# A change to a kernel

A Trainium2 kernel in raw Bass. Each change is traced through the code before it is run; then its result is given, and at the end why.

## The inputs

From the reference program:

~~~python
kernel_name = 'mk_gnn_ffn_d1_gnn_r8_b8a4d5'
~~~

The reference program's inputs, by name, type and shape:

~~~text
x: float32 [1250, 768]
src: int32 [41250]
dst: int32 [41250]
L0_gnn_W1: float32 [768, 768]
L0_gnn_att_src1: float32 [768]
L0_gnn_att_dst1: float32 [768]
L0_gnn_b1: float32 [768]
L0_gnn_W2: float32 [768, 768]
L0_gnn_att_src2: float32 [768]
L0_gnn_att_dst2: float32 [768]
L0_gnn_b2: float32 [768]
L0_ffn_Wqkv: float32 [768, 2304]
L0_ffn_Wproj: float32 [768, 768]
L0_ffn_Wrouter: float32 [768, 8]
L0_ffn_W1: float32 [8, 768, 384]
L0_ffn_W2: float32 [8, 384, 768]
L0_ffn_ln1_g: float32 [768]
L0_ffn_ln1_b: float32 [768]
L0_ffn_ln2_g: float32 [768]
L0_ffn_ln2_b: float32 [768]
~~~

## The kernel

This version passes the check below. Parts that the changes do not touch are left out, as marked.

~~~python
import numpy as np
import concourse.bass as bass
from concourse import mybir
from contextlib import ExitStack
N = 1250
P = 125
T = N // P
D = 768
KD = D // 128
HALF = D // 2
EDGES = 41250
H = 12
HD = D // H
NE = 8
FF = 384
KF = FF // 128
EPS = 1e-5
SLOPE = 0.2
FAR = 1e30
CHUNKS = [(0, 418), (418, 416), (834, 416)]
GQ = 250
NG = N // GQ
UNITS = NG * T // 2
RING = 5
LAG = 3
BANK = 512
# ... lines 27 to 33 stand in the diff
class Order:
    def __init__(self, eng, sem):
        self.eng, self.sem, self.base, self.turn, self.n = eng, sem, 0, 0, 0
    def did(self, ins):
        ins.then_inc(self.sem, 1)
        self.n += 1
    def wait(self):
        self.eng.wait_ge(self.sem, self.turn + (self.base + self.n))
    def loop(self, i, per):
        self.base, self.n, self.turn, self.per = self.base + self.n, 0, i * per, per
    def end(self, turns):
        assert self.n == self.per, (self.n, self.per)
        self.base, self.n, self.turn = self.base + turns * self.per, 0, 0
def build(nc, x, src, dst, gw1, gas1, gad1, gb1, gw2, gas2, gad2, gb2,
          wqkv, wproj, wrouter, w1, w2, ln1g, ln1b, ln2g, ln2b, out):
    f32, f32r, bf16, f16 = mybir.dt.float32, mybir.dt.float32r, mybir.dt.bfloat16, mybir.dt.float16
    i32, u32, u16 = mybir.dt.int32, mybir.dt.uint32, mybir.dt.uint16
    ALU, ACT, AX = mybir.AluOpType, mybir.ActivationFunctionType, mybir.AxisListType
    size = {f32: 4, f32r: 4, bf16: 2, f16: 2, i32: 4, u32: 4, u16: 2}
    ds = bass.ds
    hid_d = nc.dram_tensor("hid_d", (N, D), f32).ap()
    x1_d = nc.dram_tensor("x1_d", (N, D), f32).ap()
    xa_d = nc.dram_tensor("xa_d", (N, D), f32).ap()
    xn_d = nc.dram_tensor("xn_d", (N, D), f32).ap()
    base = (nc.sbuf_base + 63) // 64 * 64
    top = [0]
    def put(name, shape, dt, at=None):
        n = int(np.prod(shape[1:])) * size[dt]
        n = (n + 31) // 32 * 32
        if at is None:
            at = top[0]
            top[0] += n
        put.end = at + n
        assert base + put.end <= nc.sbuf_usable_end, (name, put.end)
        return nc.alloc_sbuf_tensor_at(name, shape, dt, offset=base + at)
    ident = put("ident", [128, 128], f32)
    ones = put("ones", [P, P], f32)
    flag = put("flag", [1, 2], i32)
# ... lines 72 to 78 left out
    lnc = put("lnc", [P, T, 6], f32)
    mcol = put("mcol", [P, 2, T], f32)
    gate = put("gate", [P, T, NE], f32)
    FREE = top[0]
    att = put("att", [P, 2, D], f32)
    brow = put("brow", [P, D], f32)
    WAT = top[0]
    whi = put("whi", [128, KD, D], f32r)
    wlo = put("wlo", [128, KD, D], f32r)
    hhi = put("hhi", [P, T, D], f32r)
    HLO = top[0]
    hlo = put("hlo", [P, T, D], f32r)
    xall = put("xall", [P, T, D], f32, at=HLO)
    cnt = put("cnt", [P, T, N], u16)
    far = put("far", [P, T, N], bf16)
    esb = put("esb", [P, N], f32)
    LAT = top[0]
    lg2 = put("lg2", [P, 2, N], f32)
    cand = put("cand", [P, N], bf16)
    tin = put("tin", [P, 2, D], f32)
    wst = put("wst", [128, 2, D], f32)
    PTAT = top[0]
    pthi = put("pthi", [P, 2, N], f32r)
    ptlo = put("ptlo", [P, 2, N], f32r)
    txhi = put("txhi", [128, 2, D - 18], f32r, at=PTAT)
    txlo = put("txlo", [128, 2, D - 18], f32r, at=put.end)
    xres = put("xres", [P, 2, D], f32, at=WAT)
    xab = put("xab", [P, 2, D], f32, at=put.end)
# ... lines 107 to 113 stand in the diff
    eraw = put("eraw", [128, 2, 3, 128], i32, at=put.end)
    efl = put("efl", [128, 2, 3, 128], f32, at=put.end)
    lohi = put("lohi", [128, 2, ECOLS], f32, at=put.end)
    viol = put("viol", [128, 4], f32, at=put.end)
    GRAPH_TOP = top[0]
    XT = FREE
    xthi = put("xthi", [128, KD, N], f32r, at=XT)
    xtlo = put("xtlo", [128, KD, N], f32r, at=put.end)
    VAT = put.end
    val = put("val", [P, H // 2, T, 128], f32, at=VAT)
    HEADS = put.end
    outt = put("outt", [128, H // 2, T * 128], f32, at=VAT)
    qst = put("qst", [128, 2, N], f32r, at=HEADS)
    q2 = put("q2", [128, 2, N], f32r, at=put.end)
    kst = put("kst", [128, 2, N], f32r, at=put.end)
    k2 = put("k2", [128, 2, N], f32r, at=put.end)
    raw = put("raw", [128, 2, N], f32, at=put.end)
    wqhi = put("wqhi", [128, 2, KD, 128], f32r, at=put.end)
    wqlo = put("wqlo", [128, 2, KD, 128], f32r, at=put.end)
    wqst = put("wqst", [128, 2, KD, 128], f32, at=put.end)
    prob = put("prob", [P, 3, 2 * GQ], f32, at=put.end)
    prhi = put("prhi", [P, RING, 2 * GQ], f32r, at=put.end)
    prlo = put("prlo", [P, RING, 2 * GQ], f32r, at=put.end)
    vhi = put("vhi", [P, 2, T, 128], f32r, at=put.end)
    vlo = put("vlo", [P, 2, T, HD], f32r, at=put.end)
# ... lines 139 to 182 left out
    with ctx:
        ps = ctx.enter_context(nc.psum_tensor("ps", [128, 8 * BANK], f32))
        sems = {}
        def sem(name):
            if name not in sems:
                sems[name] = ctx.enter_context(nc.semaphore(name))
            return sems[name]
        def bank(b, rows=128, cols=BANK):
            return ps[0:rows, b * BANK:b * BANK + cols]
        def two(b, rows, cols):
            return ps[0:rows, b * BANK:(b + 2) * BANK].rearrange("p (a c) -> p a c", a=2)[:, :, 0:cols]
# ... lines 194 to 196 left out
        def alone(eng):
            eng.sem_inc(sem("passed"), 1)
# ... lines 199 to 208 left out
        def load_split_sp(sp, n, dram, stage):
            for k in range(KD):
                if k >= 2:
                    sp.wait_ge(sem("w_lo"), KD * n + k - 1)
                sp.dma_start(stage[:, k % 2, :], dram[k * 128:(k + 1) * 128, :]).then_inc(sem(f"w_in{k % 2}"), 16)
        def split_act(act, n, stage, hi, chunks=range(KD)):
            for k in chunks:
                act.wait_ge(sem(f"w_in{k % 2}"), 16 * (KD // 2 * n + k // 2 + 1))
                act.activation(hi[:, k, :], stage[:, k % 2, :], ACT.Copy).then_inc(sem("w_hi"), 1)
# ... lines 218 to 222 left out
        def gemm_pe(pe, n, source, ready, hi, lo, whi_, wlo_):
# ... lines 224 to 243 left out
            with pe.Fori(0, T // 2 - 1) as i:
# ... lines 245 to 251 left out
        def gemm_hi(act, n, hi, t, u):
            act.wait_ge(sem("tile_raw"), t + (T * n + 3))
            act.wait_ge(sem("tile_y"), t + (T * n + 1))
            act.activation(halves(hi[:, u, :]), two(2 * u, 128, 3 * P), ACT.Copy).then_inc(sem("tile_hi"), 1)
# ... lines 256 to 259 left out
        def ring_sp(sp, n, dram, ring):
            with sp.Fori(0, T // 2) as i:
# ... lines 262 to 265 left out
        def scores_dve(dve, n, i, u):
# ... lines 267 to 271 left out
            for a, col in ((0, es), (1, ed)):
                dve.scalar_tensor_tensor(halves(lg2[:, a, 0:D]), y, 1.0, halves(att[:, a, :]), ALU.mult, ALU.mult,
# ... lines 274 to 277 left out
        def scores_act(act, n, i, u):
            t = 2 * i + u
            act.wait_ge(sem("tile_y"), t + (T * n + 3))
            act.activation(halves(hhi[:, ds(t, 1), :].rearrange("p o d -> p (o d)")), two(4 + 2 * u, P, HALF), ACT.Copy)\
                .then_inc(sem("tile_yhi"), 1)
        def h_phase_dve(dve, n):
            gemm_lo(dve, n, txhi, txlo, 0, 0)
            with dve.Fori(0, T // 2 - 1) as i:
# ... lines 286 to 292 left out
        def h_phase_act(act, n, row=None):
# ... lines 294 to 297 left out
            with act.Fori(0, T // 2 - 1) as i:
# ... lines 299 to 307 left out
        def diag_dve(dve, n):
            dve.wait_ge(sem("tile_yfree"), T * (n + 1) + 2)
            dve.tensor_scalar(ed02[:, :], ed[:, :], SLOPE, None, ALU.mult)
            dve.tensor_tensor(lg2[:, 0, :].rearrange("p (t c) -> p t c", t=T),
                              ident[0:P, 0:P].rearrange("p (o c) -> p o c", o=1).broadcast_to([P, T, P]),
                              es[:, :].rearrange("p (t o) -> p t o", o=1).broadcast_to([P, T, P]), ALU.mult)\
                .then_inc(sem("agg_diag"), 1)
        def agg_pe(pe, n):
# ... lines 316 to 336 left out
            with pe.Fori(0, T // 2 - 1) as i:
# ... lines 338 to 344 left out
        def agg_pool(pool, n, extra=None):
            pool.wait_ge(sem("agg_esb"), 2 * n + 2)
            def candidates(t):
                pool.wait_ge(sem("agg_maxed"), t + (T * n + 1))
                alone(pool)
                pool.tensor_tensor(cand[:, :], esb[:, :], far[:, ds(t, 1), :].rearrange("p o n -> p (o n)"),
                                   ALU.subtract).then_inc(sem("agg_cand"), 1)
            with pool.Fori(0, T - 4) as t:
# ... lines 353 to 357 left out
            if extra:
                with pool.Fori(0, (T - 4) // 2) as i:
                    for v in range(2):
                        extra(2 * i + (4 + v), v)
        def agg_steps(eng, step, order=None, per=0):
            for k in range(3):
                step(k, k)
            with eng.Fori(0, (T - 6) // 2) as i:
# ... lines 366 to 373 left out
        def agg_act(act, n, extra=None):
            act.wait_ge(sem("agg_esb_raw"), n + 1)
            act.activation(halves(esb[:, 0:1000]), two(0, P, 500), ACT.Copy).then_inc(sem("agg_esb"), 1)
            act.activation(esb[:, 1000:N], bank(2, P, 250), ACT.Copy).then_inc(sem("agg_esb"), 1)
            act.wait_ge(sem("agg_esb"), 2 * n + 2)
            def sloped(t, u):
                act.wait_ge(sem("agg_raw"), t + (T * n + 1))
                act.activation(lg2[:, u, :], esb[:, :], ACT.Identity, scale=SLOPE, bias=ed02[:, ds(t, 1)])\
                    .then_inc(sem("agg_sl"), 1)
            def exponential(t, u):
                act.wait_ge(sem("agg_l"), t + (T * n + 1))
                act.activation(lg2[:, u, :], lg2[:, u, :], ACT.Exp, bias=zsum[:, u, 0:1]).then_inc(sem("agg_e"), 1)
            def higher(t, u):
                act.wait_ge(sem("agg_raw"), t + (T * n + 3))
                act.wait_ge(sem("agg_sum"), t + (T * n + 1))
                act.activation(halves(pthi[:, u, 0:1000]), two(0, P, 500), ACT.Copy).then_inc(sem("agg_hi"), 1)
                act.activation(pthi[:, u, 1000:N], bank(2, P, 250), ACT.Copy).then_inc(sem("agg_hi"), 1)
# ... lines 391 to 404 left out
        def agg_dve(dve, order, n, per, before, finish, after):
            def maximum(t, u):
# ... lines 407 to 410 left out
                order.did(dve.tensor_scalar(zsum[:, u, 3:4], zsum[:, u, 2:3], ed[:, ds(t, 1)], -1.0, ALU.add, ALU.mult))
                order.wait()
                dve.scalar_tensor_tensor(zsum[:, u, 0:1], zsum[:, u, 3:4], SLOPE, zsum[:, u, 3:4], ALU.mult, ALU.min)\
                    .then_inc(sem("agg_m"), 1)
            def leaky(t, u):
                dve.wait_ge(sem("agg_sl"), t + (T * n + 1))
                dve.wait_ge(sem("agg_m"), t + (T * n + 1))
                dve.scalar_tensor_tensor(lg2[:, u, :], esb[:, :], ed[:, ds(t, 1)], lg2[:, u, :], ALU.add, ALU.max)\
                    .then_inc(sem("agg_l"), 1)
            def weigh(t, u):
                dve.wait_ge(sem("agg_e"), t + (T * n + 1))
                dve.scalar_tensor_tensor(lg2[:, u, :], lg2[:, u, :], 1.0,
                                         cnt[:, ds(t, 1), :].rearrange("p o n -> p (o n)"), ALU.mult, ALU.mult,
# ... lines 424 to 460 left out
        MAXIMA_AT, SET_M_AT, SPLIT_AT, SET_K_AT, SET_Q_AT, SPLIT_QK_AT = 22, 23, 2, 3, 7, 9
        def place(e, j):
# ... lines 463 to 466 left out
        def wait_lo(eng, p, e, j):
# ... lines 468 to 470 left out
            count = sum(by_pool(k) == pool for k in range(n + 1)) - sum(by_pool(k) == pool for k in range(n + 1, 0))
            eng.wait_ge(sem("pr_lo_pool" if pool else "pr_lo"), each * p + (count + 3))
        def attention_pe(pe):
# ... lines 474 to 509 left out
            def scores(p, e, j):
                g, kp = j // 5, j % 5
                b, ago = place(e, j)
# ... lines 513 to 571 left out
            with pe.Fori(0, H // 2 - 1) as p:
                pair(p, False)
            pair(H // 2 - 1, True)
        def attention_act(act):
            def split_qk(p):
# ... lines 577 to 579 left out
                act.activation(wqhi[:, :, :, :].rearrange("p m k c -> p (m k c)"),
                               wqst[:, :, :, :].rearrange("p m k c -> p (m k c)"), ACT.Copy).then_inc(sem("wq_hi"), 1)
            def set_raw(p, chunks=range(6)):
                if not isinstance(p, int) and chunks[0] == 0:
                    act.wait_ge(sem("qk_split"), 2 * p)
                for j in chunks:
# ... lines 586 to 588 left out
                    act.activation(raw[:, m, at:at + n], bank(c, 128, n), ACT.Copy).then_inc(sem("raw_set"), 1)
            def set_k(p, e):
# ... lines 591 to 593 left out
                act.activation(kst[64 - r:128 - r, e, :], raw[r:r + 64, 1, :], ACT.Copy).then_inc(sem("kst_set"), 1)
            def set_q(p, e):
                r = 64 * e
                act.activation(q2[r:r + 64, e, :], qst[r:r + 64, e, :].bitcast(f32), ACT.Copy).then_inc(sem("q2_set"), 1)
            def set_m(p, e):
                r = 64 * (1 - e)
                act.wait_ge(sem("m_raw"), 2 * p + e + 1)
                act.activation(halves(q2[r:r + 1, e, 0:1000]), two(0, 1, 500), ACT.Copy).then_inc(sem("m_set"), 1)
                act.activation(q2[r:r + 1, e, 1000:N], bank(2, 1, 250), ACT.Copy).then_inc(sem("m_set"), 1)
            def exps(p, e, between):
                for j in range(UNITS):
# ... lines 605 to 607 left out
                    act.activation(prhi[:, n % RING, :], bank(3 + n % 3, P, 2 * GQ), ACT.Exp, scale=float(HD) ** -0.5)
                    wait_lo(act, p, e, j - place(e, j)[1])
                    act.activation(prob[:, n % 3, :], bank(3 + n % 3, P, 2 * GQ), ACT.Exp, scale=float(HD) ** -0.5)\
# ... lines 611 to 613 left out
            def pair(p, last):
                steps = {SET_K_AT: lambda: set_k(p, 1), SET_Q_AT: lambda: set_q(p, 1), SET_M_AT: lambda: set_m(p, 1)}
                more = {}
                if not last:
                    steps[SPLIT_QK_AT] = lambda: split_qk(p + 1)
                    more = {LAG - 1: lambda: set_raw(p + 1, (5,)), SET_K_AT: lambda: set_k(p + 1, 0),
                            SET_Q_AT: lambda: set_q(p + 1, 0), SET_M_AT: lambda: set_m(p + 1, 0)}
                else:
                    for k in range(KD):
                        (steps, more)[k // 3][5 * (k % 3) + 9] = lambda k=k: split_act(act, 3, wpst, wphi, (k,))
                exps(p, 0, steps)
# ... lines 625 to 633 left out
            with act.Fori(0, H // 2 - 1) as p:
                pair(p, False)
            pair(H // 2 - 1, True)
        def lower(eng, p, e, j, done):
            n = UNITS * e + j
            eng.wait_ge(sem("exp"), PAIR * p + (n + 1 + 3))
            if done == "pr_lo_pool":
                alone(eng)
            eng.tensor_tensor(prlo[:, n % RING, :], prob[:, n % 3, :], prhi[:, n % RING, :].bitcast(f32), ALU.subtract)\
                .then_inc(sem(done), 1)
        def attention_dve(dve, order):
# ... lines 645 to 667 left out
            def outputs(p, e, g):
# ... lines 669 to 675 left out
                dve.tensor_tensor(outt[64 * e:64 * e + HD, ds(p, 1), g * GQ:(g + 1) * GQ].rearrange("c o q -> c (o q)"),
                                  ps[0:HD, b:b + GQ], rz[:, slot, :], ALU.mult).then_inc(sem("o_row"), 1)
# ... lines 678 to 698 left out
            with dve.Fori(0, H // 2 - 1) as p:
# ... lines 700 to 703 left out
        def experts_pe(pe):
# ... lines 705 to 714 left out
                        last.then_inc(sem("hid"), 1)
                pe.wait_ge(sem("w2_lo"), e + 2)
                for t in range(T):
                    u = t % 2
                    c = next(c for c, (at, n) in enumerate(CHUNKS) if (t + 1) * P <= at + n)
                    pe.wait_ge(sem("ht"), 9 * e + KF * (c + 1))
                    pe.wait_ge(sem("added"), T * e + (t + 1))
                    for h in range(2):
                        for f in range(KF):
                            last = three(pe, bank(3 + 2 * u + h, P, HALF), hthi[:, f, t * P:(t + 1) * P],
                                         htlo[:, f, t * P:(t + 1) * P], w2hi[:, f, h * HALF:(h + 1) * HALF],
                                         w2lo[:, f, h * HALF:(h + 1) * HALF], f == 0, f == KF - 1)
                    last.then_inc(sem("ey"), 1)
            with pe.Fori(0, NE) as e:
                expert(e)
        block = ctx.enter_context(nc.Block())
        x_t = x.rearrange("(t p) d -> p t d", p=P)
        bcast = lambda v: v.rearrange("(o d) -> o d", o=1).broadcast_to([P, D])
        PH_EDGES, PH_H1, PH_G1, PH_H2, PH_G2, PH_V, PH_ATT, PH_O, PH_T, PH_R = range(1, 11)
        @block.sync
        def _(sp):
            sp.wait_ge(sem("eraw_clear"), 1)
            for a, e in ((0, src), (1, dst)):
                sp.dma_start(eraw[:, a, 0:2, :], e[0:256 * 128].rearrange("(c p k) -> p c k", c=2, p=128)).then_inc(sem("edges_in"), 16)
                full = EDGES // 128 - 256
# ... lines 740 to 748 stand in the diff
            leave(sp, "sync")
            leave(sp, "sync")
            enter(sp, "sync", PH_H1, ("tensor", "vector", "scalar"))
            sp.dma_start(att[:, 0, :], bcast(gas2)).then_inc(sem("att_in"), 16)
            sp.dma_start(att[:, 1, :], bcast(gad2)).then_inc(sem("att_in"), 16)
            sp.sem_inc(sem("g1_out0"), 16)
            sp.sem_inc(sem("g1_out1"), 16)
            with sp.Fori(0, T // 2) as i:
                for u in range(2):
                    sp.wait_ge(sem("g1_row"), 2 * i + u + 1)
                    sp.dma_start(hid_d.rearrange("(t p) d -> p t d", p=P)[:, ds(2 * i + u, 1), :], tin[:, u, :])\
                        .then_inc(sem(f"g1_out{u}"), 16)
            load_split_sp(sp, 1, gw2, wst)
            for u in range(2):
                sp.wait_ge(sem(f"g1_out{u}"), 16 * (T // 2 + 1))
            sp.dma_start(brow[:, :], bcast(gb2)).then_inc(sem("brow_in"), 16)
            leave(sp, "sync")
            ring_sp(sp, 1, hid_d, tin)
            leave(sp, "sync")
            enter(sp, "sync", PH_H2)
            sp.dma_start(lnrow[:, 0, :], bcast(ln1g)).then_inc(sem("lnrow_in"), 16)
            sp.dma_start(lnrow[:, 1, :], bcast(ln1b)).then_inc(sem("lnrow_in"), 16)
            for u in range(2):
                for n in ("x1", "xa", "xn"):
                    sp.sem_inc(sem(f"{n}_out{u}"), 16)
# ... lines 774 to 782 left out
            with sp.Fori(0, T // 2 - 1) as i:
# ... lines 784 to 792 left out
            load_split_sp(sp, 2, wqkv[:, 2 * D:3 * D], wvst)
# ... lines 794 to 802 left out
            with sp.Fori(0, H // 2 - 1) as p:
                load_qk(p + 1)
            sp.wait_ge(sem("qk_raw"), 6 * (H // 2))
            load_split_sp(sp, 3, wproj, wpst)
# ... lines 807 to 810 left out
            with sp.Fori(0, T // 2) as i:
# ... lines 812 to 833 left out
            with sp.Fori(0, NE - 1) as e:
                load_w1(e + 1)
                load_w2(e + 1)
            for t in range(T):
                sp.wait_ge(sem("final"), t + 1)
                sp.dma_start(out.rearrange("(t p) d -> p t d", p=P)[:, t, :], acc[:, t, :]).then_inc(sem("out"), 16)
            sp.wait_ge(sem("out"), 16 * T)
        @block.gpsimd
        def _(pool):
            order = Order(pool, sem("pool_order"))
            pool.memset(eraw[:, :, :, :], -1).then_inc(sem("eraw_clear"), 1)
            order.did(pool.memset(ident[:, :], 0.0))
            order.did(pool.memset(ones[:, :], 1.0))
            order.did(pool.memset(edge[:, :, :], -1.0))
            order.did(pool.iota(iota[:, :], [[1, N]], base=0, channel_multiplier=0, allow_small_or_imprecise_dtypes=True))
            order.did(pool.iota(selfc[:, :], [[P, T]], base=0, channel_multiplier=1, allow_small_or_imprecise_dtypes=True))
            for j in range(T):
                start = 0 if j == 0 else STRIDE * (j - 1) + WINDOW
                end = STRIDE * j + WINDOW if j < T - 1 else ECOLS
                if start < end:
                    order.did(pool.memset(lohi[:, 0, start:end], float(P * j)))
                start, end = STRIDE * j, (STRIDE * (j + 1) if j < T - 1 else ECOLS)
                order.did(pool.memset(lohi[:, 1, start:end], float(P * (j + 1))))
            order.wait()
            order.did(pool.affine_select(out=ident[:, :], in_=ident[:, :], compare_op=ALU.not_equal, fill=1.0,
# ... lines 859 to 870 stand in the diff
            agg_pool(pool, 0, None)
            split_pool(pool, 1, wst, whi, wlo)
            leave(pool, "gpsimd")
            leave(pool, "gpsimd")
            enter(pool, "gpsimd", PH_H2)
            def affine(t, u):
                pool.wait_ge(sem("xn_normed"), t + 1)
                pool.tensor_tensor(xnb[:, u, :], xnb[:, u, :], lnrow[:, 0, :], ALU.mult).then_inc(sem("xn_scaled"), 1)
                pool.wait_ge(sem("xn_scaled"), t + 1)
                pool.tensor_tensor(xnb[:, u, :], xnb[:, u, :], lnrow[:, 1, :], ALU.add).then_inc(sem("xn_row"), 1)
            pool.wait_ge(sem("lnrow_in"), 32)
            agg_pool(pool, 1, affine)
            leave(pool, "gpsimd")
            enter(pool, "gpsimd", PH_G2)
            split_pool(pool, 2, wvst, wvhi, wvlo)
            pool.sem_inc(sem("v_copied"), 2)
            def whole(t, u):
                for part, tile, big in (("hi", vxhi, xthi), ("lo", vxlo, xtlo)):
                    if part == "hi":
                        pool.wait_ge(sem("tile_hi"), t + (2 * T + 1))
                    else:
                        pool.wait_ge(sem("tile_lo"), t + (2 * T + 3))
                    alone(pool)
                    last = pool.tensor_copy(big[:, :, ds(t * P, P)], tile[:, u, :].rearrange("p (k c) -> p k c", k=KD))
                last.then_inc(sem("v_copied"), 1)
            with pool.Fori(0, T // 2) as i:
# ... lines 897 to 913 left out
            def set_v(p, e, part):
                values = val[:, ds(p, 1), :, HD * e:HD * (e + 1)].rearrange("p o t c -> p (o t) c")
                if part == 0:
                    pool.wait_ge(sem("pv"), PAIR * p + (UNITS * e - UNITS + PV0))
                    alone(pool)
                    pool.tensor_copy(vhi[:, e, :, 0:HD], values).then_inc(sem("v_hi"), 1)
                else:
                    pool.wait_ge(sem("v_hi"), 2 * p + (e + 1))
                    alone(pool)
                    pool.tensor_tensor(vlo[:, e, :, :], values, vhi[:, e, :, 0:HD].bitcast(f32), ALU.subtract)\
                        .then_inc(sem("v_set"), 1)
            def head(p, e, steps):
                for j in range(UNITS):
                    if by_pool(j):
                        lower(pool, p, e, j, "pr_lo_pool")
                    if j in steps:
                        steps[j]()
# ... lines 931 to 934 left out
            with pool.Fori(0, H // 2 - 1) as p:
                head(p, 0, {0: lambda: set_v(p, 1, 0), 5: lambda: set_v(p, 1, 1), 10: lambda: split_qk(p + 1)})
                head(p, 1, {0: lambda: set_v(p + 1, 0, 0), 5: lambda: set_v(p + 1, 0, 1)})
            steps, more = {0: lambda: set_v(H // 2 - 1, 1, 0), 5: lambda: set_v(H // 2 - 1, 1, 1)}, {}
            for k in range(KD):
                (steps, more)[k // 3][5 * (k % 3) + 10] = lambda k=k: split_pool(pool, 3, wpst, wphi, wplo, (k,))
            head(H // 2 - 1, 0, steps)
# ... lines 942 to 946 left out
            def second(t, u, i):
# ... lines 948 to 950 left out
                alone(pool)
                pool.tensor_tensor(xt_, xt_, row2[:, 0, :], ALU.mult).then_inc(sem("n2_scaled"), 1)
                pool.wait_ge(sem(f"x1r_in{u}"), 16 * i + 16)
                alone(pool)
                pool.tensor_tensor(at_, at_, x1in[:, u, :], ALU.add).then_inc(sem("x1r_free"), 1)
                pool.wait_ge(sem("n2_scaled"), t + 1)
                alone(pool)
                pool.tensor_tensor(xt_, xt_, row2[:, 1, :], ALU.add).then_inc(sem("n2_row"), 1)
            with pool.Fori(0, T // 2) as i:
# ... lines 960 to 963 left out
            pool.sem_inc(sem("w1_lo"), 1)
            pool.sem_inc(sem("w2_lo"), 1)
            def split_w(n, e, st, hi, lo):
                pool.wait_ge(sem(f"{n}_hi"), e + 1)
                pool.tensor_tensor(lo[:, :, :], st[:, :, :], hi[:, :, :].bitcast(f32), ALU.subtract)\
                    .then_inc(sem(f"{n}_lo"), 1)
            split_w("w1", 0, w1st, w1hi, w1lo)
            leave(pool, "gpsimd")
            enter(pool, "gpsimd", PH_T, ("tensor", "vector", "scalar"))
            pool.iota(iota8[:, :], [[1, NE]], base=0, channel_multiplier=0, allow_small_or_imprecise_dtypes=True)\
                .then_inc(sem("iota8"), 1)
            leave(pool, "gpsimd")
            with pool.Fori(0, NE - 1) as e:
                split_w("w2", e, w2st, w2hi, w2lo)
                split_w("w1", e + 1, w1st, w1hi, w1lo)
            split_w("w2", NE - 1, w2st, w2hi, w2lo)
        @block.tensor
        def _(pe):
            pe.wait_ge(sem("consts"), 1)
            pe.wait_ge(sem("edges_f"), 1)
            for a in range(2):
                for c in range(3):
                    last = pe.transpose(ps[:, a * BANK + c * 128:a * BANK + (c + 1) * 128], efl[:, a, c, :], ident[:, :])
            last.then_inc(sem("edges_t"), 1)
            pe.wait_ge(sem("viol"), 1)
# ... lines 989 to 1017 stand in the diff
            with pe.Else():
                count_edges(ALL_STEPS)
            leave(pe, "tensor")
            enter(pe, "tensor", PH_EDGES)
            def ready_x(t, u):
                pe.wait_ge(sem("h1_row"), t + 1)
            pe.wait_ge(sem("w_lo"), KD * 1)
            gemm_pe(pe, 0, lambda t, u: tin[:, u, :], ready_x, txhi, txlo, whi, wlo)
            leave(pe, "tensor")
            enter(pe, "tensor", PH_H1, ("vector", "scalar"))
            agg_pe(pe, 0)
            leave(pe, "tensor")
            enter(pe, "tensor", PH_G1)
            pe.wait_ge(sem("w_lo"), KD * 2)
            def slot_ready(m):
                def ready(t, u):
                    pe.wait_ge(sem(f"tile_in{u}"), 8 * t + (8 * T * m + 16 - 8 * u))
                return ready
            gemm_pe(pe, 1, lambda t, u: tin[:, u, :], slot_ready(0), txhi, txlo, whi, wlo)
            leave(pe, "tensor")
            enter(pe, "tensor", PH_H2, ("vector", "scalar"))
            agg_pe(pe, 1)
            leave(pe, "tensor")
            enter(pe, "tensor", PH_G2)
            pe.wait_ge(sem("w_lo"), KD * 3)
# ... lines 1043 to 1047 left out
            enter(pe, "tensor", PH_ATT)
            pe.wait_ge(sem("w_lo"), KD * 4)
            gemm_pe(pe, 3, None, None, oxhi, oxlo, wphi, wplo)
            leave(pe, "tensor")
            enter(pe, "tensor", PH_O)
            pe.sem_inc(sem("t2_raw"), 2)
            for t in range(T):
                pe.wait_ge(sem("t2_lo"), t + 1)
                for k in range(KD):
                    at = (t % 2 * 2 + k // 3) * BANK + k % 3 * P
                    last = pe.transpose(ps[:, at:at + P], xn2[:, t, k * 128:(k + 1) * 128], ident[0:P, 0:P])
                last.then_inc(sem("t2_raw"), 1)
            leave(pe, "tensor")
            enter(pe, "tensor", PH_T)
            pe.wait_ge(sem("wr_split"), 1)
            for c, (at, n) in enumerate(CHUNKS):
                for k in range(KD):
                    last = three(pe, bank(c, NE, n), wrhi[:, k, :], wrlo[:, k, :], yhi[:, k, at:at + n],
                                 ylo[:, k, at:at + n], k == 0, k == KD - 1)
                last.then_inc(sem("logt_raw"), 1)
            pe.wait_ge(sem("logt"), 3)
            for t in range(T):
                last = pe.transpose(ps[0:P, 3 * BANK + t * NE:3 * BANK + (t + 1) * NE], logt[:, t * P:(t + 1) * P], ident[0:NE, 0:NE])
            last.then_inc(sem("logit_raw"), 1)
            leave(pe, "tensor")
            enter(pe, "tensor", PH_R, ("vector", "scalar"))
# ... lines 1074 to 1096 stand in the diff
                    got = ps[0:P, 3 * v * BANK:3 * v * BANK + N]
                    act.activation(cnt[:, ds(2 * jj + v, 1), :].rearrange("p o n -> p (o n)"), got, ACT.Copy)
                    act.activation(far[:, ds(2 * jj + v, 1), :].rearrange("p o n -> p (o n)"), got, ACT.Relu,
                                   scale=-FAR, bias=viol[0:P, 2:3]).then_inc(sem("block_read"), 1)
            act.wait_ge(sem("ln_rstd"), 1)
            leave(act, "scalar")
            enter(act, "scalar", PH_EDGES, ("vector",))
            def normed(t, u):
                act.wait_ge(sem("tile_raw"), t + 1)
                act.activation(tin[:, u, :], xall[:, ds(t, 1), :].rearrange("p o d -> p (o d)"), ACT.Copy,
                               scale=lnc[:, ds(t, 1), 5:6].rearrange("p o c -> p (o c)")).then_inc(sem("h1_row"), 1)
            h_phase_act(act, 0, normed)
            leave(act, "scalar")
            enter(act, "scalar", PH_H1, ("tensor", "vector"))
            agg_act(act, 0, None)
            split_act(act, 1, wst, whi)
            leave(act, "scalar")
            enter(act, "scalar", PH_G1)
            h_phase_act(act, 1)
            leave(act, "scalar")
            enter(act, "scalar", PH_H2)
            def norms(s, k):
                a, b = 0 <= k - 2 < T, 0 <= k - 3 < T
                u, v = k % 2, (k - 3) % 2
                if a:
                    act.wait_ge(sem("var_a"), s - 1)
                    act.activation(stat[:, u, 1:2], stat[:, u, 1:2], ACT.Sqrt).then_inc(sem("root_a"), 1)
                if b:
                    act.wait_ge(sem("var_b"), s - 2)
                    act.activation(stat[:, v, 5:6], stat[:, v, 5:6], ACT.Sqrt).then_inc(sem("root_b"), 1)
                if a:
                    act.wait_ge(sem("rstd_a"), s - 1)
                    act.wait_ge(sem(f"xa_out{u}"), 8 * s + (16 - 8 * u) - 16)
                    act.activation(xab[:, u, :], tin[:, u, :], ACT.Identity, scale=stat[:, u, 2:3], bias=stat[:, u, 3:4])\
                        .then_inc(sem("xa_row"), 1)
                if b:
                    act.wait_ge(sem("rstd_b"), s - 2)
                    act.wait_ge(sem(f"xn_out{v}"), 8 * s + (16 - 8 * v) - 24)
                    act.activation(xnb[:, v, :], xab[:, v, :], ACT.Identity, scale=stat[:, v, 6:7], bias=stat[:, v, 7:8])\
# ... lines 1136 to 1139 left out
            split_act(act, 2, wvst, wvhi)
# ... lines 1141 to 1143 left out
            def v_out(t, u):
                act.wait_ge(sem("tile_y"), t + (2 * T + 3))
                act.activation(val[:, :, ds(t, 1), :].rearrange("p (a r) o c -> p a r (o c)", a=2),
                               two(4 + 2 * u, P, HALF).rearrange("p a (r c) -> p a r c", c=128), ACT.Copy)\
                    .then_inc(sem("tile_yfree"), 1)
            v_hi(0, 0)
            with act.Fori(0, T // 2 - 1) as i:
# ... lines 1151 to 1162 left out
            def norm2(t, u):
                act.wait_ge(sem("var_c"), t + 1)
                act.activation(stat[:, u, 1:2], stat[:, u, 1:2], ACT.Sqrt).then_inc(sem("root_c"), 1)
                act.wait_ge(sem("rstd_c"), t + 1)
                act.activation(xn2[:, ds(t, 1), :].rearrange("p o d -> p (o d)"),
                               acc[:, ds(t, 1), :].rearrange("p o d -> p (o d)"), ACT.Identity,
                               scale=stat[:, u, 2:3], bias=stat[:, u, 3:4]).then_inc(sem("n2_normed"), 1)
            def o_hi(t, u):
                act.wait_ge(sem("tile_y"), t + (3 * T + 1))
                act.activation(oxhi[:, u, :].rearrange("p (k c) -> p k c", k=KD), outt[:, :, ds(t * P, P)], ACT.Copy)\
                    .then_inc(sem("tile_hi"), 1)
            o_hi(0, 0)
            with act.Fori(0, T // 2 - 1) as i:
# ... lines 1176 to 1184 left out
            with act.Fori(0, T // 2) as i:
                for u in range(2):
                    t = 2 * i + u
                    act.wait_ge(sem("t2_raw"), t + 3)
                    act.activation(yhi[:, :, ds(t * P, P)].rearrange("p (a k) c -> p a k c", a=2),
                                   two(2 * u, 128, 3 * P).rearrange("p a (k c) -> p a k c", c=P), ACT.Copy)\
                        .then_inc(sem("t2_hi"), 1)
            def split_w(n, e, st, hi):
                act.wait_ge(sem(f"{n}_in"), 16 * e + 16)
                act.activation(hi[:, :, :].rearrange("p k c -> p (k c)"), st[:, :, :].rearrange("p k c -> p (k c)"), ACT.Copy)\
# ... lines 1195 to 1199 left out
            act.activation(wrhi[:, :, :], wrst[:, :, :], ACT.Copy).then_inc(sem("wr_hi"), 1)
            for c, (at, n) in enumerate(CHUNKS):
                act.wait_ge(sem("logt_raw"), c + 1)
                act.activation(logt[:, at:at + n], bank(c, NE, n), ACT.Copy).then_inc(sem("logt"), 1)
# ... lines 1204 to 1207 left out
            act.sem_inc(sem("gelu"), 3)
            def expert(e, more):
                act.wait_ge(sem("hid"), 9 * e + 1)
                split_w("w2", e, w2st, w2hi)
                for j in range(KF * len(CHUNKS)):
                    c, f = j // KF, j % KF
                    n = CHUNKS[c][1]
                    act.wait_ge(sem("hid"), 9 * e + (j + 1))
                    act.wait_ge(sem("ht_free"), 9 * e + (j + 1))
                    act.activation(gel[:, j % 3, 0:n], bank(j % 3, 128, n), ACT.Gelu).then_inc(sem("gelu"), 1)
                if more:
                    split_w("w1", e + 1, w1st, w1hi)
            with act.Fori(0, NE - 1) as e:
                expert(e, True)
            expert(NE - 1, False)
        @block.vector
        def _(dve):
            order = Order(dve, sem("dve_order"))
            dve.sem_inc(sem("tile_lo"), 2)
            dve.sem_inc(sem("tile_yfree"), 2)
            dve.sem_inc(sem("agg_lo"), 1)
            dve.sem_inc(sem("agg_read"), 2)
            dve.sem_inc(sem("agg_maxed"), 1)
            dve.wait_ge(sem("consts"), 1)
            dve.wait_ge(sem("edges_in"), 96)
# ... lines 1233 to 1238 stand in the diff
            d_ = edge[:, 1, :]
            order.did(dve.tensor_tensor(lohi[:, 0, :], d_, lohi[:, 0, :], ALU.is_lt))
            order.did(dve.tensor_tensor(lohi[:, 1, :], d_, lohi[:, 1, :], ALU.is_ge))
            order.wait()
            order.did(dve.tensor_tensor(lohi[:, 0, :], lohi[:, 0, :], lohi[:, 1, :], ALU.add))
            order.wait()
            dve.scalar_tensor_tensor(lohi[:, 1, :], d_, 0.0, lohi[:, 0, :], ALU.is_ge, ALU.mult, accum_out=viol[:, 0:1])\
                .then_inc(sem("viol"), 1)
            dve.wait_ge(sem("viol_sum"), 1)
            dve.tensor_scalar(flag[0:1, 0:1], ps[0:1, 2 * BANK:2 * BANK + 1], 0.0, None, ALU.is_gt).then_inc(sem("flag"), 1)
# ... lines 1249 to 1266 stand in the diff
                        turn(r, False)
            with dve.If(spread == 0):
                one_hots(NEAR_STEPS, STRIDE)
            with dve.Else():
                one_hots(ALL_STEPS, 0)
            dve.wait_ge(sem("ln_sqrt"), 1)
            dve.reciprocal(lnc[:, :, 5:6], lnc[:, :, 4:5]).then_inc(sem("ln_rstd"), 1)
            leave(dve, "vector")
            dve.wait_ge(sem("att_in"), 32)
            h_phase_dve(dve, 0)
            diag_dve(dve, 0)
            leave(dve, "vector")
            enter(dve, "vector", PH_H1, ("tensor", "scalar"))
            dve.wait_ge(sem("brow_in"), 16)
            dve.wait_ge(sem("agg_esb"), 2)
            def finish1(t, u):
                dve.wait_ge(sem(f"g1_out{u}"), 8 * t + (16 - 8 * u))
                order.did(dve.scalar_tensor_tensor(halves(tin[:, u, :]), two(3 + 2 * u, P, HALF), zsum[:, u, 5:6],
                                                   halves(brow[:, :]), ALU.mult, ALU.add))
                order.wait()
                dve.sem_inc(sem("agg_read"), 1)
                dve.tensor_scalar(tin[:, u, :], tin[:, u, :], 0.0, None, ALU.max).then_inc(sem("g1_row"), 1)
            nothing = lambda s, k: None
            agg_dve(dve, order, 0, 4, nothing, finish1, nothing)
            leave(dve, "vector")
# ... lines 1292 to 1299 left out
            def moments(row, u, c, v):
# ... lines 1301 to 1303 left out
                alone(dve)
                order.did(dve.bn_aggr(stat[:, u, c:c + 2], bn[:, u, :]))
                order.wait()
                dve.tensor_scalar(stat[:, u, c + 1:c + 2], stat[:, u, c + 1:c + 2], EPS, None, ALU.add).then_inc(sem(f"var_{v}"), 1)
            def inverse(t, u, c, v):
# ... lines 1309 to 1311 left out
                dve.scalar_tensor_tensor(stat[:, u, c + 3:c + 4], stat[:, u, c:c + 1], -1.0, stat[:, u, c + 2:c + 3],
                                         ALU.mult, ALU.mult).then_inc(sem(f"rstd_{v}"), 1)
            def finish2(t, u):
                dve.wait_ge(sem(f"x1_out{u}"), 8 * t + (16 - 8 * u))
                order.did(dve.scalar_tensor_tensor(halves(tin[:, u, :]), two(3 + 2 * u, P, HALF), zsum[:, u, 5:6],
                                                   halves(brow[:, :]), ALU.mult, ALU.add))
# ... lines 1318 to 1320 left out
                order.did(dve.tensor_tensor(tin[:, u, :], tin[:, u, :], xres[:, u, :], ALU.add))
# ... lines 1322 to 1337 left out
            with dve.Fori(0, T // 2) as i:
# ... lines 1339 to 1346 left out
            def residual(t, u):
# ... lines 1348 to 1350 left out
                order.did(dve.tensor_tensor(halves(row), two(4 + 2 * u, P, HALF), halves(xain[:, u, :]), ALU.add))
# ... lines 1352 to 1362 left out
            with dve.Fori(0, T // 2 - 1) as i:
# ... lines 1364 to 1375 left out
            with dve.Fori(0, T // 2) as i:
# ... lines 1377 to 1401 left out
            order.did(dve.tensor_scalar(gcol[:, :, 0:1], gcol[:, :, 1:2], 1.0, None, ALU.add))
# ... lines 1403 to 1405 left out
            order.did(dve.tensor_tensor(gcol[:, :, 3:4], gcol[:, :, 1:2], gcol[:, :, 2:3], ALU.mult))
            dve.wait_ge(sem("iota8"), 1)
            for w in range(2):
                order.did(dve.tensor_tensor(hot[:, w, :, :], iota8[:, :].rearrange("p (o e) -> p o e", o=1).broadcast_to([P, T, NE]),
                                            ixf[:, :, w:w + 1].broadcast_to([P, T, NE]), ALU.is_equal))
            order.wait()
            for w in range(2):
                order.did(dve.tensor_tensor(hot[:, w, :, :], hot[:, w, :, :],
                                            gcol[:, :, 2 + w:3 + w].broadcast_to([P, T, NE]), ALU.mult))
            order.wait()
            order.did(dve.tensor_tensor(gate[:, :, :], hot[:, 0, :, :], hot[:, 1, :, :], ALU.add))
# ... lines 1417 to 1421 left out
            def expert(e, last):
# ... lines 1423 to 1432 left out
                for t in range(T):
                    dve.wait_ge(sem("ey"), T * e + (t + 1))
                    dve.scalar_tensor_tensor(halves(acc[:, t, :]), two(3 + 2 * (t % 2), P, HALF), gate[:, t, ds(e, 1)],
                                             halves(acc[:, t, :]), ALU.mult, ALU.add).then_inc(sem("added"), 1)
# ... lines 1437 to 1439 left out
            with dve.Fori(0, NE - 1) as e:
# ... lines 1441 to 1458 left out
~~~

## The check

Each version is built for the chip and then run in the instruction-level simulator with its race detector on. The run must end, and the outputs must be finite and agree with the reference within bounds. A version can fail by a data race, a semaphore race, a deadlock, NaN or inf, wrong values, a read of memory that it has not written, or a refusal by the build. The simulator fills memory that was never written with NaN and refuses most reads of bytes that still belong to an earlier tile.

## Change 1, to the kernel above

~~~diff
--- before.py
+++ after.py
@@ -27,7 +27,7 @@
 EROWS = -(-EDGES // 128)
 LEAD = 3
 ECOLS = LEAD + 3 * 128
-ALL_STEPS = 1 + LEAD + EROWS + (-(1 + LEAD + EROWS)) % 4
+ALL_STEPS = 1 + LEAD + EROWS + (-(1 + LEAD + EROWS)) % 8
 STRIDE = 32
 NEAR_STEPS = 40
 WINDOW = NEAR_STEPS - 1
@@ -107,7 +107,7 @@
     xnb = put("xnb", [P, 2, D], f32, at=put.end)
     lnrow = put("lnrow", [P, 2, D], f32, at=put.end)
     ohs = put("ohs", [128, 4, N], f16, at=LAT)
-    ohd = put("ohd", [128, 4, P], f16, at=PTAT)
+    ohd = put("ohd", [128, 8, P], f16, at=PTAT)
     iota = put("iota", [128, N], f16, at=put.end)
     edge = put("edge", [128, 2, ECOLS], f32, at=put.end)
     selfc = put("selfc", [128, T], f32, at=put.end)
@@ -740,9 +740,9 @@
                 sp.dma_start(eraw[0:full, a, 2, :], e[256 * 128:(256 + full) * 128].rearrange("(p k) -> p k", p=full)).then_inc(sem("edges_in"), 16)
                 sp.dma_start(eraw[full:full + 1, a, 2, 0:EDGES % 128],
                              e[(256 + full) * 128:EDGES].rearrange("(p k) -> p k", p=1)).then_inc(sem("edges_in"), 16)
+            load_split_sp(sp, 0, gw1, wst)
             for g in range(2):
                 sp.dma_start(xall[:, 5 * g:5 * g + 5, :], x_t[:, 5 * g:5 * g + 5, :]).then_inc(sem(f"x_in{g}"), 16)
-            load_split_sp(sp, 0, gw1, wst)
             sp.dma_start(att[:, 0, :], bcast(gas1)).then_inc(sem("att_in"), 16)
             sp.dma_start(att[:, 1, :], bcast(gad1)).then_inc(sem("att_in"), 16)
             sp.dma_start(brow[:, :], bcast(gb1)).then_inc(sem("brow_in"), 16)
@@ -859,12 +859,34 @@
                                          base=0, pattern=[[-1, 128]], channel_multiplier=1))
             order.wait()
             pool.sem_inc(sem("consts"), 1)
-            for t in range(T):
-                pool.wait_ge(sem("ln_sum"), t + 1)
-                pool.tensor_scalar(lnc[:, t, 1:2], lnc[:, t, 0:1], -1.0 / D, None, ALU.mult).then_inc(sem("ln_mean"), 1)
-            pool.wait_ge(sem("ln_sq"), T)
-            pool.tensor_scalar(lnc[:, :, 3:4], lnc[:, :, 2:3], 1.0 / D, EPS, ALU.mult, ALU.add).then_inc(sem("ln_var"), 1)
             split_pool(pool, 0, wst, whi, wlo)
+            pool.wait_ge(sem("flag"), 1)
+            spread = pool.value_load(flag[0:1, 0:1], min_val=0, max_val=1)
+            def one_hots(steps, stride):
+                with pool.Fori(0, T) as j:
+                    block = iota[:, ds(j * P, P)].rearrange("e (o c) -> e o c", o=1)
+                    def batch(place, count, cols):
+                        return pool.tensor_tensor(ohd[:, place:place + count, :], block.broadcast_to([128, count, P]),
+                                                  cols.rearrange("e (c o) -> e c o", o=1).broadcast_to([128, count, P]),
+                                                  ALU.is_equal)
+                    def turn(r, first):
+                        for b in range(2):
+                            pool.wait_ge(sem("oh_free"), j * steps + r * 8 + (4 * b + 4))
+                            alone(pool)
+                            q = r * 8 + (4 * b - 1)
+                            if first and b == 0:
+                                batch(0, 1, selfc[:, ds(j, 1)])
+                                last = batch(1, 3, edge[:, 1, ds(j * stride, 3)])
+                            else:
+                                last = batch(4 * b, 4, edge[:, 1, ds(j * stride + q, 4)])
+                            last.then_inc(sem("ohd_ready"), 1)
+                    turn(0, True)
+                    with pool.Fori(1, steps // 8) as r:
+                        turn(r, False)
+            with pool.If(spread == 0):
+                one_hots(NEAR_STEPS, STRIDE)
+            with pool.Else():
+                one_hots(ALL_STEPS, 0)
             leave(pool, "gpsimd")
             leave(pool, "gpsimd")
             enter(pool, "gpsimd", PH_H1, ("tensor", "vector", "scalar"))
@@ -989,29 +1011,32 @@
             pe.matmul(ps[0:1, 2 * BANK:2 * BANK + 1], viol[:, 0:1], viol[:, 1:2], start=True, stop=True).then_inc(sem("viol_sum"), 1)
             pe.wait_ge(sem("flag"), 1)
             spread = pe.value_load(flag[0:1, 0:1], min_val=0, max_val=1)
-            pe.sem_inc(sem("oh_free"), 4)
+            pe.sem_inc(sem("oh_free"), 8)
+            pe.sem_inc(sem("block_read"), 2)
             pe.sem_inc(sem("tile_raw"), 2)
             pe.sem_inc(sem("tile_y"), 2)
             pe.sem_inc(sem("agg_raw"), 2)
             pe.sem_inc(sem("agg_sum"), 2)
             def count_edges(steps):
-                turns = steps // 4
+                turns = steps // 8
                 with pe.Fori(0, T // 2) as jj:
                     for v in range(2):
                         pe.wait_ge(sem("block_read"), 2 * jj + v + 1)
                         def turn(r, first, last):
-                            for u in range(4):
-                                pe.wait_ge(sem("oh_ready"), (2 * jj + v) * steps + r * 4 + (u + 1))
+                            for u in range(8):
+                                pe.wait_ge(sem("oh_ready"), (2 * jj + v) * steps + r * 8 + (u + 1))
+                                if u % 4 == 0:
+                                    pe.wait_ge(sem("ohd_ready"), (2 * jj + v) * (2 * turns) + r * 2 + (u // 4 + 1))
                                 for c, (a, b) in enumerate(((0, 512), (512, 1024), (1024, N))):
                                     mm = pe.matmul(ps[0:P, (3 * v + c) * BANK:(3 * v + c) * BANK + b - a],
-                                                   ohd[:, u, :], ohs[:, u, a:b],
-                                                   start=first and u == 0, stop=last and u == 3)
+                                                   ohd[:, u, :], ohs[:, u % 4, a:b],
+                                                   start=first and u == 0, stop=last and u == 7)
                                 mm.then_inc(sem("oh_free"), 1)
                         turn(0, True, False)
                         with pe.Fori(1, turns - 1) as r:
                             turn(r, False, False)
                         turn(turns - 1, False, True)
-                        pe.wait_ge(sem("oh_free"), (2 * jj + v + 1) * steps + 4)
+                        pe.wait_ge(sem("oh_free"), (2 * jj + v + 1) * steps + 8)
                         pe.sem_inc(sem("block_done"), 1)
             with pe.If(spread == 0):
                 count_edges(NEAR_STEPS)
@@ -1074,23 +1099,26 @@
             experts_pe(pe)
         @block.scalar
         def _(act):
+            split_act(act, 0, wst, whi)
             for t in range(T):
                 act.wait_ge(sem(f"x_in{t // 5}"), 16)
                 if t:
                     act.wait_ge(sem("ln_sum"), t)
                 act.activation(esb[:, 0:D], xall[:, t, :], ACT.Copy, accum_out=lnc[:, t, 0:1]).then_inc(sem("ln_sum"), 1)
+            act.wait_ge(sem("ln_sum"), T)
+            act.activation(lnc[:, :, 1:2], lnc[:, :, 0:1], ACT.Copy, scale=-1.0 / D).then_inc(sem("ln_mean"), 1)
+            act.wait_ge(sem("ln_mean"), 1)
             for t in range(T):
-                act.wait_ge(sem("ln_mean"), t + 1)
                 act.activation(xall[:, t, :], xall[:, t, :], ACT.Identity, bias=lnc[:, t, 1:2]).then_inc(sem("ln_cen"), 1)
             act.wait_ge(sem("ln_cen"), T)
             for t in range(T):
                 if t:
                     act.wait_ge(sem("ln_sq"), t)
                 act.activation(esb[:, 0:D], xall[:, t, :], ACT.Square, accum_out=lnc[:, t, 2:3]).then_inc(sem("ln_sq"), 1)
-            split_act(act, 0, wst, whi)
-            act.wait_ge(sem("ln_var"), 1)
-            act.activation(lnc[:, :, 4:5], lnc[:, :, 3:4], ACT.Sqrt).then_inc(sem("ln_sqrt"), 1)
-            act.sem_inc(sem("block_read"), 2)
+            act.wait_ge(sem("ln_sq"), T)
+            act.wait_ge(sem("eps"), 1)
+            act.activation(lnc[:, :, 4:5], lnc[:, :, 2:3], ACT.Sqrt, scale=1.0 / D, bias=viol[0:P, 3:4])\
+                .then_inc(sem("ln_sqrt"), 1)
             with act.Fori(0, T // 2) as jj:
                 for v in range(2):
                     act.wait_ge(sem("block_done"), 2 * jj + v + 1)
@@ -1233,6 +1261,7 @@
             dve.tensor_copy(efl[:, :, :, :], eraw[:, :, :, :]).then_inc(sem("edges_f"), 1)
             order.did(dve.memset(viol[:, 1:2], 1.0))
             order.did(dve.memset(viol[:, 2:3], FAR))
+            dve.memset(viol[:, 3:4], EPS).then_inc(sem("eps"), 1)
             dve.wait_ge(sem("edges_t"), 1)
             order.did(dve.tensor_copy(edge[:, :, LEAD:ECOLS], two(0, 128, 384)))
             order.wait()
@@ -1249,18 +1278,13 @@
             dve.wait_ge(sem("flag"), 1)
             spread = dve.value_load(flag[0:1, 0:1], min_val=0, max_val=1)
             def one_hots(steps, stride):
-                turns = steps // 4
+                turns = steps // 8
                 with dve.Fori(0, T) as j:
                     def turn(r, first):
-                        for u in range(4):
-                            dve.wait_ge(sem("oh_free"), j * steps + r * 4 + (u + 1))
-                            if first and u == 0:
-                                s_col = d_col = selfc[:, ds(j, 1)]
-                            else:
-                                q = (j * stride + r * 4 + (u - 1)) if stride else (r * 4 + (u - 1))
-                                s_col, d_col = edge[:, 0, ds(q, 1)], edge[:, 1, ds(q, 1)]
-                            dve.tensor_scalar(ohd[:, u, :], iota[:, ds(j * P, P)], d_col, None, ALU.is_equal)
-                            dve.tensor_scalar(ohs[:, u, :], iota[:, :], s_col, None, ALU.is_equal)\
+                        for u in range(8):
+                            dve.wait_ge(sem("oh_free"), j * steps + r * 8 + (u + 5))
+                            s_col = selfc[:, ds(j, 1)] if first and u == 0 else edge[:, 0, ds(j * stride + r * 8 + (u - 1), 1)]
+                            dve.tensor_scalar(ohs[:, u % 4, :], iota[:, :], s_col, None, ALU.is_equal)\
                                 .then_inc(sem("oh_ready"), 1)
                     turn(0, True)
                     with dve.Fori(1, turns) as r:
~~~

### Trace

1. The diff, hunk by hunk.
 - `ALL_STEPS`: rounded to a multiple of 8.
 - `ohd`: 4 slots become 8; everything chained after it at `PTAT` moves.
 - sync: `load_split_sp(sp, 0, gw1, wst)` moves ahead of the two `xall` loads.
 - gpsimd: the `ln_mean`/`ln_var` work goes; `value_load` of `flag` and a `one_hots` that writes `ohd` come in, with new semaphore `ohd_ready`.
 - tensor: `oh_free` seed 8, `block_read` seed 2, turns of 8 steps, slots `ohd[:, u]` and `ohs[:, u % 4]`.
 - scalar: `split_act` goes first, the means are made here, Sqrt takes `scale=1.0 / D` and bias `viol[0:P, 3:4]`; the `block_read` seed goes.
 - vector: memset of `viol[:, 3:4]` with semaphore `eps`; only `ohs` is built.

2. Step counts. `EROWS` = ceil(41250/128) = 323. 1+3+323 = 327, and (-327) % 8 = 1, so `ALL_STEPS` is 328 as before. Turns are 41, and 5 for `NEAR_STEPS` = 40. PE does turn 0, turns 1 to turns-2, and the last turn: 5 or 41 turns of 8. Highest edge column with stride 32: 288 + 32 + 6 = 326; with stride 0: 320 + 6 = 326. `ECOLS` is 387, so both fit.

3. Layout at `PTAT` in bytes: `ohd` 2000 padded to 2016, `iota` 2528 (ends 4544), `edge` 3104 (7648), `selfc` 64 (7712), `eraw` 3072 (10784), `efl` 3072 (13856), `lohi` 3104 (16960), `viol` 32 (16992). `pthi` and `ptlo` reserve 2 × 10016 = 20032. The chain stays below `GRAPH_TOP`.

4. Can Pool overwrite an `ohd` slot still being read? Let G = j*steps + 8r + 4b. Slots 4b to 4b+3 last held steps G-8 to G-5. `oh_free` after step G-5 is 8 + G-4 = G+4. Pool waits for `j * steps + r * 8 + (4 * b + 4)` = G+4. First trip: waits for 4 and 8, both met by the seed. Second turn, b=0: waits for 12, so steps 0 to 3 are done. Near path, j=9, r=4, b=1: G=396, wait 400; steps 388 to 391 are done. Exact.

5. `ohs` has 4 slots. Step s reuses the slot of s-4, whose completion makes `oh_free` 8 + s-3 = s+5. DVE waits for `j * steps + r * 8 + (u + 5)`. At s=0 the wait is 5 (seed 8); at s=3 it is 8; at s=4 it is 9, needing step 0. Exact, and `u % 4` agrees on both engines since 8 is a multiple of 4.

6. Readiness. `oh_ready` gets one per step and PE waits for block*steps + 8r + u + 1. `ohd_ready` gets one per batch, 2 per turn: PE waits for block*2*turns + 2r + 1 at u=0 and + 2 at u=4. For block 1 near, r=0: 11 and 12, after 10 from block 0. In the first batch `batch(0, 1, selfc...)` carries no increment; only `batch(1, 3, ...)` does. Can slot 0 be unfinished? The Trainium skill's GPSIMD page says each core starts instruction N+1 as soon as it finishes its share of N, and completion needs all eight cores. The second batch complete on every core therefore puts the first behind it. Both batches write the same partitions per core, and neither reads the other's result.

7. Are the same columns used? Old step u of turn r used column 4r+u-1. New Pool batches: r=0, b=0 gives self plus columns 0 to 2; b=1 gives 3 to 6; r=1, b=0 gives 7 to 10. DVE's source column is 8r+u-1. Source and destination agree per step. With stride 0, `j * stride` is now formed as an expression times zero, where the old code branched around it. Its value is 0; how the builder treats it is not shown, and nothing printed rules it out.

8. Who wrote what Pool reads? `iota` and `selfc` are Pool's own, before `order.wait()` and `consts`. `edge` columns from `LEAD` on come from DVE's `tensor_copy`, followed by `order.wait()`; `flag` is incremented later and Pool waits for it. The first 3 columns hold Pool's memset -1. `flag[0:1, 0:1]` is written before its own increment. `block` is a local name in `one_hots`, so `nc.Block` is untouched.

9. Operands. Inputs are an f16 block and f32 columns, each [128, count, 125] with a zero step, all in SBUF; the output is f16. Pool touches no PSUM. The partition step stays in dim 0. `iota` reaches 1249, exact in f16. The Trainium skill does not say that `is_equal` or mixed input dtypes are refused on GPSIMD. The port lock shared with VectorE only blocks for a time.

10. Overlays after the count. `txhi` covers bytes 0 to 6016 and `txlo` 6016 to 12032, over `ohd`, `iota`, `edge` and `selfc`. DVE shows no `enter` before `h_phase_dve`, and ACT enters `PH_EDGES` only against vector. Could these writes overtake Pool's reads? ACT's `gemm_hi` waits for `tile_raw` >= t+3, above PE's seed of 2, so PE must have transposed tile 0. PE got there only past every `ohd_ready` wait, hence past all Pool batches. `gemm_lo`'s body is left out, but its `txlo` result is raw minus hi by its arguments, so it too needs the tile. PE's own reads of `ohd` ended before `(2 * jj + v + 1) * steps + 8` was met.

11. `block_read`. PE adds 2 in program order before its waits for 1 and 2. The wait for 3 needs one ACT increment, which follows `block_done` 1. Only one sequence of increments can meet each value. Banks 0 and 1 hold transposed edges read by DVE; bank 2 holds the sum read for `flag`. Both reads precede `flag`, for which PE waits before matmuls. The two halves use banks 0-2 and 3-5.
 The end wait: after block 0 near, `oh_free` is 8+40 = 48, and PE waits for 40+8. Closed.

12. Start-up cycle? SP issues edges, then gw1 chunks 0 and 1, then waits for `w_lo` 1. ACT's first work is `split_act`, needing only `w_in`. Pool's `split_pool` follows `consts`, whose inputs need nothing from ACT. So `w_lo` advances, SP reaches x, and ACT goes on. DVE and PE reach `flag` on edges alone. Pool enters `one_hots` after split 0. No loop.

13. Layer norm on ACT. `ln_sum` >= T precedes the mean copy, and `ln_mean` >= 1 precedes its use as bias; the skill warns that a same-engine read without a semaphore is stale, and here each has one. `ln_sq` >= T and `eps` >= 1 precede Sqrt, which computes sqrt(sum/D + EPS), the old value. `esb` rewrites are separated by `ln_sum` and `ln_sq` waits. Column 3 of `lnc` has no printed reader left; DVE reads column 4. The removed waits on `ln_mean` >= t+1 and `ln_var` have their Pool producers removed. `viol` column 3 shares no bytes with the columns DVE writes later.

14. Weighing. No count is off, and each moved read has its writer ordered. The riskiest new access is Pool's write into recycled `ohd` slots, closed by `pool.wait_ge(sem("oh_free"), j * steps + r * 8 + (4 * b + 4))`. What remains is a build objection to the mixed-dtype compare on Pool or to the zero-stride index. The forecast is a pass.

Verdict before the run: it passes the check (chance of passing: 84 in 100).

### Result

The version was refused by the build.

~~~text
AssertionError: tensor_tensor on nc.gpsimd: is_equal with in0 dt.float16, in1 dt.float32 and out dt.float16 has no Pool-engine datapath: with a floating-point out the Pool engine runs only pow, or add, subtract and mult on floating-point inputs (neuron-cc: NCC_IBIR766 "the Pool engine only supports pow/add/subtract/mult for float TensorTensor", or NCC_IXCG966 / NCC_IXCG083 when in0 is a 32- or 64-bit integer); use nc.vector.tensor_tensor
  line 887, in _: one_hots(NEAR_STEPS, STRIDE)
  line 883, in one_hots: turn(0, True)
  line 878, in turn: batch(0, 1, selfc[:, ds(j, 1)])
  line 869, in batch: return pool.tensor_tensor(ohd[:, place:place + count, :], block.broadcast_to([128, count, P]),
~~~

## Trying a fix

The build refuses `is_equal` in `pool.tensor_tensor` with in0 float16, in1 float32 and out float16: for a floating-point output that Pool form has only pow, add, subtract and mult. The call is `batch(0, 1, selfc[:, ds(j, 1)])`, reached from `one_hots(NEAR_STEPS, STRIDE)`, and `batch` makes all later calls alike. Change 1 brought it in by turning the per-step `dve.tensor_scalar` for `ohd` into a tensor-by-tensor compare on Pool. Matching the dtypes would not help, since the operation itself is outside the list. A repair must keep the compare on Pool in another form: `tensor_scalar` with one [128, 1] column per slot, as the old Vector line had. Moving it to Vector would undo the change. No other printed Pool `tensor_tensor` compares.

~~~diff
--- before.py
+++ after.py
@@ -865,19 +865,11 @@
             def one_hots(steps, stride):
                 with pool.Fori(0, T) as j:
-                    block = iota[:, ds(j * P, P)].rearrange("e (o c) -> e o c", o=1)
-                    def batch(place, count, cols):
-                        return pool.tensor_tensor(ohd[:, place:place + count, :], block.broadcast_to([128, count, P]),
-                                                  cols.rearrange("e (c o) -> e c o", o=1).broadcast_to([128, count, P]),
-                                                  ALU.is_equal)
                     def turn(r, first):
                         for b in range(2):
                             pool.wait_ge(sem("oh_free"), j * steps + r * 8 + (4 * b + 4))
                             alone(pool)
-                            q = r * 8 + (4 * b - 1)
-                            if first and b == 0:
-                                batch(0, 1, selfc[:, ds(j, 1)])
-                                last = batch(1, 3, edge[:, 1, ds(j * stride, 3)])
-                            else:
-                                last = batch(4 * b, 4, edge[:, 1, ds(j * stride + q, 4)])
+                            for u in range(4 * b, 4 * b + 4):
+                                d_col = selfc[:, ds(j, 1)] if first and u == 0 else edge[:, 1, ds(j * stride + r * 8 + (u - 1), 1)]
+                                last = pool.tensor_scalar(ohd[:, u, :], iota[:, ds(j * P, P)], d_col, None, ALU.is_equal)
                             last.then_inc(sem("ohd_ready"), 1)
                     turn(0, True)
~~~

The refused form is gone. Slots, columns and the one `ohd_ready` per four slots stay, so the waits on PE and Pool keep their counts; each core finishes its shares in order, and the fourth instruction's completion covers the first three. The new risk is that Pool also refuses the compare as `tensor_scalar` with a float32 column. The first refusal may also have hidden an objection to `j * stride` with stride 0. A pass is likelier than not. Chance of passing: 76 in 100.

The patched version passed the check.

The run confirms that the build takes `is_equal` as `pool.tensor_scalar` with these dtypes, and that the zero-stride index builds; it was not run on a chip. The patch cures the fault for the check and leaves the waits as they were. It gives up the batched compare: eight instructions a turn instead of two or three. "Moving it to Vector would undo the change" is too strong: only the Pool share would be lost. "A repair must keep the compare on Pool" is too strong as well: the message itself names `nc.vector.tensor_tensor` as a form the build takes.

## Why change 1 failed

The deciding rule is the builder's: it judges operation, engine, input dtypes and output dtype of one instruction form together, while the program is being built, so no semaphore value or loop trip plays a part. Before the change both one-hots were made by `dve.tensor_scalar`, and the printed Pool `tensor_tensor` calls used `ALU.subtract`, `ALU.mult` or `ALU.add`, which are allowed.

On a chip. The build refuses this version, so no program exists and nothing reaches a chip.

The trace in hindsight. Step 9 went wrong. It checked shapes, memory and partition step, then took a missing refusal as leave. Operation, instruction form, engine and output dtype had to be tested together: Pool, `tensor_tensor`, `ALU.is_equal`, f16 output. In the kernel as printed before the change, `is_equal` on tensors appears only under `dve`. That contrast marked the call as new in kind, though only the builder's rule decides it.

Step 14 came near with "a build objection to the mixed-dtype compare on Pool", but stressed the dtype mix. The patched version keeps an f16 input beside an f32 column on Pool, as a scalar operand, and passes. The other doubt, the zero-stride index, is settled: the patched version has `j * stride + r * 8 + (u - 1)` on both Pool and the vector engine.

Step 10 was incomplete: `txlo` ends at 12032, so it also covers `eraw` and the first part of `efl`, which starts at 10784.

To carry over. When a change moves an elementwise operation from the vector engine to Pool, check the operation together with its instruction form and its input and output dtypes against the builder's list for Pool. With a floating-point output, `tensor_tensor` there runs only pow, or add, subtract and mult on floating-point inputs; a comparison is one of the operations refused.
